# A change to a kernel

A Trainium2 kernel in raw Bass. Each change is traced through the code before it is run; then its result is given, and at the end why.

## The inputs

The reference program's inputs, by name, type and shape:

~~~text
x: float32 [8, 128, 256]
ctx_2048: float32 [8, 128, 256]
L0_attn_W_in: float32 [768, 256]
L0_attn_b_in: float32 [768]
L0_attn_W_out: float32 [256, 256]
L0_attn_b_out: float32 [256]
L0_xattn_W_fc: float32 [256, 256]
L0_xattn_b_fc: float32 [256]
L0_xattn_W_q: float32 [256, 256]
L0_xattn_b_q: float32 [256]
L0_xattn_W_k: float32 [256, 256]
L0_xattn_b_k: float32 [256]
L0_xattn_W_v: float32 [256, 256, 1, 1]
L0_xattn_b_v: float32 [256]
L0_ffn_gate_weight: float32 [64, 256]
L0_ffn_gate_up_weights: float32 [64, 256, 192]
L0_ffn_down_weights: float32 [64, 96, 256]
L1_attn_Wq: float32 [256, 256]
L1_attn_bq: float32 [256]
L1_attn_Wk: float32 [256, 256]
L1_attn_bk: float32 [256]
L1_attn_Wv: float32 [256, 256]
L1_attn_bv: float32 [256]
L1_attn_Wg: float32 [256, 256]
L1_attn_bg: float32 [256]
L1_attn_Wo: float32 [256, 256]
L1_attn_bo: float32 [256]
L1_xattn_Wq: float32 [512, 256]
L1_xattn_Wk: float32 [256, 64]
L1_xattn_Wv: float32 [256, 64]
L1_xattn_Wsk: float32 [256, 64]
L1_xattn_Wsv: float32 [256, 64]
L1_xattn_Wo: float32 [256, 256]
L1_ffn_router_weight: float32 [8, 256]
L1_ffn_gate_up_proj: float32 [8, 352, 256]
L1_ffn_down_proj: float32 [8, 256, 176]
L1_ffn_sh_gate_w: float32 [704, 256]
L1_ffn_sh_up_w: float32 [704, 256]
L1_ffn_sh_down_w: float32 [256, 704]
L1_ffn_shared_gate_w: float32 [1, 256]
~~~

## The kernel

This version passes the check below. Parts that the changes do not touch are left out, as marked.

~~~python
from contextlib import ExitStack
import numpy as np
import concourse.bass as bass
from concourse import mybir
F32 = mybir.dt.float32
F32R = mybir.dt.float32r
BF16 = mybir.dt.bfloat16
ALU = mybir.AluOpType
ACT = mybir.ActivationFunctionType
AX = mybir.AxisListType
P = 128
B = 8
T = B * P
D = 256
C = D // P
# ... lines 16 to 23 left out
UNITS_OF = {"C": E0 * I0, "F": E1 * I1 + ISH}
BLOCKS = {L: -(-n // P) for L, n in UNITS_OF.items()}
# ... lines 26 to 31 left out
def build(nc, a, out):
    ctx = ExitStack()
    with ctx:
        def sb(name, shape, dt=F32):
            return ctx.enter_context(nc.sbuf_tensor(name, shape, dt))
        sems = {}
        def S(name):
            if name not in sems:
                sems[name] = ctx.enter_context(nc.semaphore(name))
            return sems[name]
# ... lines 42 to 78 left out
            for n in names.split():
                weight(layer, n)
        braw = arena[0:96, filled["DE"]:filled["DE"] + 5 * D + P]
        filled["DE"] += 5 * D + P
        assert filled["DE"] <= arena.shape[1]
        loads["D"].append((braw, a["D_brow"]))
        gmask = const("E", "group_mask")
        smask = [const("E", f"smask{h}_bf16", BF16) for h in range(2)]
        tmask = [const("E", f"tmask{h}_bf16", BF16) for h in range(2)]
        refT = [sb(f"refT{u}", [P, C, P]) for u in range(4)]
        supT = [sb(f"supT{u}", [P, C, P]) for u in range(2)]
        qT = [sb(f"qT{u}", [P, C, P]) for u in range(2)]
        kbd = [sb(f"kbd{u}", [P, C, 8, P]) for u in range(2)]
        k2 = [m[:, 0, 0:2 * C, :].rearrange("p (c s) k -> p c s k", c=C) for m in kbd]
        bk2 = [sb(f"bk2{L}", [P, C, 2]) for L in "AB"]
        shared = [sb(f"shared{u}", [P, KV1 * G1 * P], F32R) for u in range(3)]
        qm = [m[:, :].rearrange("p (g h q) -> p g h q", g=KV1, h=2) for m in shared]
        kT = [[sb(f"kT{u}{t}", [P, 2 * P], F32R) for t in range(2)] for u in range(3)]
        vE = [sb(f"vE{u}", [P, 3 * KV1 * VW]) for u in range(3)]
        mcol = [sb(f"mcol{u}", [P, 32]) for u in range(2)]
        mhi = [sb(f"mhi{r}", [16, P], F32R) for r in range(2)]
        mlo = [sb(f"mlo{r}", [16, P], F32R) for r in range(2)]
        v = [sb(f"v{u}", [P, 2 * D]) for u in range(2)]
        e = [sb(f"e{u}", [P, 1024]) for u in range(2)]
        pT = [sb(f"pT{u}", [P, 1024]) for u in range(2)]
        mx = [sb(f"mx{u}", [P, 8]) for u in range(2)]
        v3 = [x[:, :].rearrange("p (h w) -> p h w", w=VW)[:, :, 0:DH0] for x in v]
        oT = sb("oT", [P, 2, HALF])
        rden = sb("rden", [P, 2, 16])
        an = sb("an", [P, D])
        aT = sb("aT", [P, C, P])
        xb = [sb(f"xb{u}", [P, D]) for u in range(2)]
        z1 = sb("zsum", [P, D])
        z = [sb(f"z{u}", [P, D]) for u in range(2)]
# ... lines 113 to 119 stand in the diff
        rstd = [sb(f"rstd{u}", [P, 1]) for u in range(2)]
        minus_half = sb("minus_half", [P, 4])
        ra = e[0][:, 512:1024]
        rb = e[1][:, 0:512]
        rr = e[1][:, 512:1024]
        rn = pT[0][:, 0:512]
        re = pT[0][:, 512:1024]
        f = [sb(f"f{u}", [P, 2 * D]) for u in range(2)]
        eg = [supT[u][:, :, :].rearrange("p c q -> p (c q)") for u in range(2)]
        qfT = qT[0]
        qst = [kbd[1][:, 0, 4 * t:4 * t + 4, :].rearrange("p h k -> p (h k)") for t in range(2)]
        flat = kbd[0][:, :, :, :].rearrange("p c h k -> p (c h k)").bitcast(F32R)
        qh, ql = flat[:, 0:D], flat[:, D:2 * D]
        kh, kl = flat[0:64, 2 * D:3 * D], flat[0:64, 3 * D:4 * D]
        gm = oT[:, 0, :].rearrange("p (n c k) -> p n c k", n=2, c=C)
        rows96 = shared[2][0:96, 0:5 * D + P]
        brow = shared[2][0:96, 0:5 * D]
        ones96 = shared[2][0:96, 5 * D:5 * D + P]
        den = sb("den", [P, 16])
        dinv = sb("dinv", [P, 16])
        r2 = sb("r2", [P, D])
        small = [m[:, :, :].rearrange("p c q -> p (c q)") for m in (qT[0], supT[0], supT[1])]
        ROUTE = {"B": dict(lg=pT[0][:, 0:512], rep=pT[0][:, 512:1024], msk=pT[1][:, 0:512], ex=pT[1][:, 512:1024],
                           em=oT[:, 1, :], cm=oT[:, 0, :]),
                 "E": dict(lg=small[0][:, 0:128], rep=small[1][:, 0:128], msk=small[1][:, 128:192],
                           ex=small[1][:, 192:256], em=small[2][:, 0:64], cm=small[2][:, 64:192])}
        RW = {"B": E0, "E": 16}
        NE = {"B": E0, "E": E1, "C": E0, "F": E1}
        top = sb("top", [P, B, 8])
        esum = sb("esum", [P, B])
        einv = sb("einv", [P, B])
        sg = sb("sg", [P, B])
        sg1 = sb("sg1", [P, B])
        cT = sb("cT", [64, T])
        XH, XL = (shared[0][:, k * C * T:(k + 1) * C * T].rearrange("p (c t) -> p c t", c=C) for k in range(2))
        WCOLS = C * 2 * P + D
        NW = 4
        wraw = [sb(f"wraw{k}", [P, WCOLS]) for k in range(NW)]
        wh, wl = ([shared[1][:, (2 * k + u) * WCOLS:(2 * k + u + 1) * WCOLS] for u in range(2)] for k in range(2))
        wbc = [kbd[k // 2][:, k % 2].rearrange("p h k -> p (h k)") for k in range(NW)]
        sgt = [e[u][:, 0:HALF] for u in range(2)]
        a1 = [e[u][:, HALF:2 * HALF] for u in range(2)]
# ... lines 162 to 167 stand in the diff
        shared_row = nc.dram_tensor("shared_row", [1, T], F32).ap()
        ps = ctx.enter_context(nc.psum_tensor("ps", [P, 8, HALF], F32))
        SC = ps[:, 0:4, :].rearrange("p r (c s k) -> p r c s k", c=C, s=2)
        PT = [ps[:, 4 + s, :] for s in range(2)]
        OB = ps[:, 6, :]
        MB = ps[:, 7, :]
        Y = ps[:, 0:4, :]
        GU = [[ps[:, 4 + 2 * t + s, :] for s in range(2)] for t in range(2)]
        def tok(b):
            return bass.ds(b * P, P)
        def bc(ap, axis, n):
            x = ap.unsqueeze(axis)
            shape = list(x.shape)
            shape[axis] = n
            return x.to_broadcast(shape)
        ORDER = "ABCDEF"
        def nb(L, n):
            return ORDER.index(L) * B + n
        def nh(L, n):
            return (L == "F") * 2 * BLOCKS["C"] + n
        def nm(L, per_block, n):
            return (L == "F") * per_block * BLOCKS["C"] + n
        def nt(L, k, n):
            return (L == "F") * 16 * (BLOCKS["C"] // NW - (k < 2)) + n
        BEFORE = {"B": "A", "C": "B", "D": "C", "E": "D", "F": "E"}
        NEXT_IS_MOE = ("B", "E")
        def loaded(eng, layer):
            eng.wait_ge(S(f"{layer}_loaded"), 16 * len(loads[layer]))
        def settle(eng):
            eng.sem_inc(S("settled"), 1)
        def before_done(eng, L):
            if L in BEFORE:
                p = BEFORE[L]
                eng.wait_ge(S("xt"), nb(L, 1))
# ... lines 202 to 217 left out
        def moe_loads(sp, L):
# ... lines 219 to 226 left out
            for k in range(NW):
                weights(k, k)
            for k in range(ahead):
                sp.wait_ge(S("m_wl"), nm(L, 2, 2 * k + 2))
                settle(sp)
                weights(NW + k, k)
# ... lines 233 to 242 left out
            for k in range(2, NW):
# ... lines 244 to 252 left out
            def refill(j, k):
                done = (j - 1) * (2 * NW) + 2 * k + 2
                if not first(j - 1) or k >= ahead:
                    sp.wait_ge(S("m_wl"), nm(L, 2, done))
                    settle(sp)
                    weights(j * NW + k, k)
                sp.wait_ge(S("m_a2"), nm(L, 2, done))
                settle(sp)
                token_weights(j * NW + k, k)
            for k in range(NW):
                refill(1, k)
            if L == "C":
                for M in ("D", "E"):
                    for t, src in loads[M]:
                        sp.dma_start(t[tuple(slice(None) for _ in t.shape)], src).then_inc(S(f"{M}_loaded"), 16)
            with sp.Fori(2, BLOCKS[L] // NW) as j:
                for k in range(NW):
                    refill(j, k)
            for k in range(BLOCKS[L] % NW):
                refill(BLOCKS[L] // NW, k)
        @block.sync
        def _(sp):
            sp.sem_inc(S("z"), 1)
            sp.sem_inc(S("xt"), 1)
            def load_weights(L):
                for t, src in loads[L]:
                    sp.dma_start(t[tuple(slice(None) for _ in t.shape)], src).then_inc(S(f"{L}_loaded"), 16)
# ... lines 280 to 303 left out
            def maxima_rows(b, r):
                for n, (part, have) in enumerate(((mhi, "E_mhi"), (mlo, "E_mlo"))):
# ... lines 306 to 312 left out
            for t in range(B + 1):
                ep, es = at(t), at(t - 1)
                if ep is not None:
                    spread_queries(ep, 0, False)
                    spread_queries(ep, 0, True)
                    spread_queries(ep, 1, True)
                    spread_keys(ep, 0)
                    spread_queries(ep, 1, False)
                if es is not None:
                    maxima_rows(es, 0)
                if ep is not None:
                    spread_keys(ep, 1)
# ... lines 325 to 342 left out
        def pe_keep_pace(pe, bank, n):
            for _ in range(n):
                pe.matmul(ps[:, bank, :], ident16[:, :], bc(ident16[:, :], 1, 4), start=True, stop=True,
                          skip_group_check=True)
        def pe_self_cross(pe):
            def sup_context(i):
                L, b = item(i)
                if i == B:
                    loaded(pe, "B")
# ... lines 352 to 362 left out
            def project_keys(i):
# ... lines 364 to 368 left out
                if i == 2:
                    loaded(pe, "A3")
                pe_T(pe, PT[0][:, D:2 * D], W[L, "wk"], sources(i)[1]).then_inc(S("kps"), 1)
            def project_values(i):
# ... lines 373 to 377 left out
                else:
                    loaded(pe, "A1")
# ... lines 380 to 386 left out
            def scores(i):
                L, b = item(i)
                if i == 0:
                    loaded(pe, "A2")
# ... lines 391 to 400 left out
                for c in range(C):
                    for r in range(4):
                        lo = slice(32 * r, 32 * r + 32)
                        mm = pe.matmul(ps[:, r, c * D:(c + 1) * D], qT[i % 2][lo, c, :], k2[i % 2][lo, c],
                                       start=(L == "B"), stop=True, tile_position=(32 * r, 0), skip_group_check=True)
# ... lines 406 to 469 left out
            loaded(pe, "A0")
            for t in range(2 * B + 5):
# ... lines 472 to 489 left out
                if t == 2 * B + 1:
                    pe.wait_ge(S("v"), 2 * B)
                    pe_keep_pace(pe, 5, 5)
                elif t == 2 * B + 2:
                    pe_keep_pace(pe, 5, 3)
# ... lines 495 to 502 left out
                if t == 2 * B + 1:
                    pe_keep_pace(pe, 6, 3)
                if lv:
                    second_transposes(t - 2, 0)
                if t == 2 * B + 2:
                    pe_keep_pace(pe, 5, 4)
                elif t == 2 * B + 4:
                    pe_gate_up(pe, "C", 0, 0, 0, (1,))
                    pe_keep_pace(pe, 6, 4)
# ... lines 512 to 531 left out
        def pe_linear_cross(pe):
            def project(b):
# ... lines 534 to 537 left out
                for n, w in ((0, "wqk"), (1, "wgv")) if b < B - 1 else ((1, "wgv"), (0, "wqk")):
# ... lines 539 to 541 left out
                    pe.matmul(ps[:, n, :], ones96[:, :], brow[:, n * HALF:(n + 1) * HALF], start=True, stop=False)
# ... lines 543 to 545 left out
            def sums(b):
# ... lines 547 to 556 left out
                for n, rows in enumerate((P // 2, P)):
# ... lines 558 to 564 left out
            def numerators(b):
                if b > 0:
                    pe.wait_ge(S("D_an"), b)
                if b < 2:
                    pe_keep_pace(pe, 5, 3)
# ... lines 570 to 584 left out
            def linear_project(b):
# ... lines 586 to 588 left out
                pe.matmul(y_, ones96[:, :], brow[:, 2 * HALF:], start=True, stop=False)
# ... lines 590 to 628 left out
            def queries(b):
# ... lines 630 to 635 left out
                for half in range(2):
                    cols = slice(half * P, (half + 1) * P)
                    for k in range(2 * C):
                        src = (CTXT if k < C else XT)[:, k % C, tok(b)]
                        mm = pe.matmul(PROJ[:, cols], W["E", "wq"][:, k, cols], src,
# ... lines 641 to 661 left out
            def scores(b, k):
# ... lines 663 to 667 left out
                if b == 0 and k == 0:
                    pe.wait_ge(S("D_v"), B)
                    pe.wait_ge(S("D_qf"), B)
                    pe_keep_pace(pe, 1, 6)
# ... lines 672 to 674 left out
                if b == 0 and k >= 3:
                    pe_keep_pace(pe, 3, 2)
# ... lines 677 to 731 left out
                                  bc(tmask[1][:, :].rearrange("p (n q) -> p n q", n=2), 2, 4), start=True, stop=False,
                                  skip_group_check=True)
                    for i in range(2):
                        mm = pe.matmul(bank[:, i * D:(i + 1) * D], k_[t][0:KM, (1 - i) * P:(2 - i) * P], q_[0:KM, g, 1],
                                       start=False, stop=True, skip_group_check=True)
                mm.then_inc(S("E_sts"), 1)
            def values(b, r):
                n0 = b * STEPS + 6 * r
                v_ = ring(b)[2]
                pe.wait_ge(S("E_exp"), n0 + 6)
                if b == 0 and r == 0:
                    pe.wait_ge(S("z"), nb("D", B + 1))
                else:
                    pe.wait_ge(S("E_ot"), 2 * b + r)
                for tile_ in range(3):
                    for i in range(4):
                        g, lo = 4 * r + i, 32 * i
                        if tile_ == 0:
                            p_ = PRING[(n0 + 3 * (i // 2)) % 8][:, (i % 2) * D:(i % 2 + 1) * D]
                        else:
                            p_ = PRING[(n0 + 3 * (i // 2) + 1 + i % 2) % 8][:, (tile_ - 1) * D:tile_ * D]
                        at_ = (tile_ * KV1 + g) * VW
                        mm = pe.matmul(OBK[lo:lo + VW, (tile_ > 0) * D:(tile_ > 0) * D + D], v_[:, at_:at_ + VW], p_,
                                       start=(tile_ < 2), stop=(tile_ != 1), tile_position=(0, lo),
                                       skip_group_check=True)
                mm.then_inc(S("E_pv"), 1)
            def out_rows(b, r):
                pe.wait_ge(S("E_ot"), 2 * b + r + 1)
                if r == 0:
                    pe.wait_ge(S("xt"), nb("E", b + 1))
                else:
                    pe.wait_ge(S("E_an"), 2 * b + 1)
                for j in range(G1):
                    mm = pe.transpose(MB[:, j * P:(j + 1) * P], oT[:, r, (j % 2 * 2 + j // 2) * P:(j % 2 * 2 + j // 2 + 1) * P], ident[:, :])
# ... lines 766 to 772 stand in the diff
                if at(t - 5) is not None:
                    linear_x_T(t - 5)
                if at(t - 3) is not None:
                    linear_out_T(t - 3)
                if t == B - 1:
                    loaded(pe, "E")
                    queries(0)
                if at(t) is not None:
                    project(t)
                else:
                    keys_values(0)
                if t == 0:
                    pe_expert_x_T(pe, 1)
                elif t == 1:
                    pe.wait_ge(S("xt"), nb("D", 1))
                if at(t - 1) is not None:
                    sums(t - 1)
                if at(t - 3) is not None:
                    linear_project(t - 3)
            for t in range(B + 1, 2 * B + 2):
                dn, do, dx = at(t - 2), at(t - 3), LATE.get(t, ())
                ep, es, ev, ef, el = (at(t - B - n) for n in range(5))
                for k in range(STEPS):
                    if k == 0 and dn is not None:
                        numerators(dn)
                    if k % 3 == 0 and k // 3 < len(dx):
                        linear_x_T(dx[k // 3])
                    if k == 0 and do is not None:
                        linear_out_T(do)
                    if es is not None:
                        scores(es, k)
                    if k == 4 and ef is not None:
                        out_rows(ef, 0)
                    if k == 4 and ep is not None:
                        keys_values(ep)
                    if k == 6 and ef is not None:
                        out_rows(ef, 1)
# ... lines 810 to 815 left out
                    if k == 1 and ef is not None:
                        values(ef, 1)
                    if k == 1 and el is not None:
                        x_T(el)
                    if k == 1 and ep is not None:
                        queries(ep)
                    if k == 2 and do is not None:
                        linear_project(do)
                    if k == 8 and ef is not None:
                        out_T(ef)
                    if k == 8 and ev is not None:
                        values(ev, 0)
                    if k == 9 and ef is not None:
                        out_project(ef)
# ... lines 830 to 834 left out
            pe_keep_pace(pe, 2, 3)
# ... lines 836 to 846 left out
            pe_keep_pace(pe, 2, 4)
# ... lines 848 to 864 left out
        def pe_token_weights(pe, L, x, h):
            pe.wait_ge(S(f"{BEFORE[L]}_cT"), h + 1)
            if (x, h) == (0, 1):
                pe.wait_ge(S(f"{BEFORE[L]}_lgm"), 2)
            cols = slice(x * P, (x + 1) * P) if L == "C" else slice(0, P)
            pe.matmul(ps[:, SPREAD[x, h], :], sel[L][:, cols], cT[0:NE[L], h * HALF:(h + 1) * HALF],
                      start=True, stop=True).then_inc(S("m_sel"), 1)
        def pe_gate_up(pe, L, x, u, t, parts=(0, 1)):
            if t == 0:
                pe.wait_ge(S("m_wl"), nm(L, 2, x * 2 + 1))
            if first(x):
                pe.wait_ge(S(f"{BEFORE[L]}_xl"), 4 * t + 4)
            else:
                pe.wait_ge(S("m_a1"), nm(L, 2, x * 2 + t - 1))
            for s in parts:
                i = 0
                for w, xx in ((wh, XH), (wl, XH), (wh, XL)):
                    for c in range(C):
                        mm = pe.matmul(GU[t][s], w[u][:, (c * 2 + s) * P:(c * 2 + s + 1) * P],
                                       xx[:, c, t * HALF:(t + 1) * HALF], start=(i == 0), stop=(i == 5))
                        i += 1
                mm.then_inc(S("m_gu"), 1)
        def pe_expert_x_T(pe, h):
            for b in range(4 * h, 4 * h + 4):
                if b in (2, 3):
                    pe.wait_ge(S("rows23"), b - 1)
                else:
                    pe.wait_ge(S("xn"), nb("C", b + 1))
                for c in range(C):
                    mm = pe.transpose(ps[:, 4 * h + 2 * c, (b % 4) * P:(b % 4 + 1) * P],
                                      X[:, b, c * P:(c + 1) * P], ident[:, :])
                mm.then_inc(S("xtr"), 1)
        def pe_moe(pe, L):
            n = BLOCKS[L]
            def gate_up(x, u, t):
                pe_gate_up(pe, L, x, u, t)
# ... lines 901 to 913 stand in the diff
            pe_token_weights(pe, L, 1, 0)
            pe_gate_up(pe, L, 0, 0, 1, (0,))
            pe_combine_T(pe, BEFORE[L], 1)
            pe_gate_up(pe, L, 0, 0, 1, (1,))
            pe_token_weights(pe, L, 0, 1)
            pe_token_weights(pe, L, 1, 1)
            gate_up(1, 1, 0)
            pe.wait_ge(S("m_spread"), 4 * (L == "F") + 2)
            down(0, 0, 0)
            gate_up(1, 1, 1)
            before_done(pe, L)
            pe.wait_ge(S("m_spread"), 4 * (L == "F") + 4)
            down(0, 0, 1)
            for t in range(2):
                gate_up(2, 0, t)
                down(1, 1, t)
            with pe.Fori(1, (n - 1) // 2) as j:
                for s in range(2):
                    for t in range(2):
                        gate_up(j * 2 + 1 + s, 1 - s, t)
                        down(j * 2 + s, s, t)
            if n % 2 == 0:
                for t in range(2):
                    gate_up(n - 1, 1, t)
                    down(n - 2, 0, t)
            for t in range(2):
                down(n - 1, (n - 1) % 2, t)
            if L == "C":
                pe_keep_pace(pe, 7, 4)
            for b in range(B):
                if b % 4 == 0:
                    pe.wait_ge(S("m_yt"), (L == "F") * 2 * C + b // 2 + 2)
                for c in range(C):
                    at = (b % 2) * D + c * P
                    mm = pe.transpose(ps[:, 4 + b // 2, at:at + P], ysb[c][:, b * P:(b + 1) * P], ident[:, :])
                mm.then_inc(S("y"), 1)
            if L == "C":
                pe_keep_pace(pe, 3, 18)
                pe_expert_x_T(pe, 0)
                pe_keep_pace(pe, 3, 5)
# ... lines 954 to 966 left out
        def act_self_cross(act):
# ... lines 968 to 982 left out
            def queries(i):
                L, b = item(i)
                act.wait_ge(S("qps"), i + 1)
                if i == 0:
                    loaded(act, "A1")
# ... lines 988 to 1021 left out
            loaded(act, "A0")
            for t in range(2 * B + 5):
# ... lines 1024 to 1034 left out
                if lc == "B":
                    if t == B:
                        loaded(act, "B")
# ... lines 1038 to 1054 left out
        def act_linear_cross(act):
# ... lines 1056 to 1149 left out
            loaded(act, "D")
            for t in range(B + 1):
# ... lines 1152 to 1155 left out
                if t == B - 1:
                    loaded(act, "E")
# ... lines 1158 to 1169 left out
            for t in range(B + 1, 2 * B + 2):
                do, dx = at(t - 3), LATE.get(t, ())
                ep, es, ev, ef, el = (at(t - B - n) for n in range(5))
                for k in range(STEPS):
# ... lines 1174 to 1183 left out
                    if k == 1 and ef is not None:
                        outputs(ef, 1)
                    if k == 1 and ep is not None:
                        high_queries(ep)
# ... lines 1188 to 1191 left out
                    if k == 3 and ep is not None:
                        high_keys(ep)
                    if k == 4 and ep is not None:
                        values_copy(ep)
                    if k == 5 and es is not None:
                        high_maxima(es, 0)
                    if k == 6 and ef is not None:
                        out_T(ef)
                    if k == 8 and ev is not None:
                        outputs(ev, 0)
                    if k >= 10 and ep is not None:
                        masks(ep, k - 10)
# ... lines 1204 to 1216 left out
        def act_exponentials(act, L, h):
            n_e, half = NE[L], slice(4 * h, 4 * h + 4)
# ... lines 1219 to 1237 left out
        def act_moe(act, L):
            n = BLOCKS[L]
# ... lines 1240 to 1244 left out
            def high(x, t):
# ... lines 1246 to 1248 left out
                act.activation(ah[t][:, :], a2[t], ACT.Copy).then_inc(S("ah"), 1)
# ... lines 1250 to 1270 left out
            def normalized(batches, have):
                for b in batches:
                    act.activation(X[:, b, :], zsb[b // 4][:, (b % 4) * D:(b % 4 + 1) * D], ACT.Identity,
                                   scale=rstd8[:, b:b + 1], bias=shift8[:, b:b + 1]).then_inc(S(have), 1)
# ... lines 1275 to 1294 left out
        def dve_self_cross(dve):
            def masked_biases(n):
                L = "AB"[n]
                loaded(dve, "A0" if L == "A" else L)
# ... lines 1299 to 1305 left out
            def subtract(i, u):
# ... lines 1307 to 1310 left out
                dve.tensor_tensor(e[u][:, :].rearrange("p (h k) -> p h k", h=8), s3, bc(mx[u][:, :], 2, P),
                                  ALU.subtract).then_inc(S("sub"), 1)
            def values(i):
# ... lines 1314 to 1316 left out
                if i == 0:
                    loaded(dve, "A1")
# ... lines 1319 to 1348 left out
            def statistics(i):
                L, b = item(i)
                dve_stats(dve, L, b, i % 2)
            def normalized(i):
# ... lines 1353 to 1355 left out
                dve.tensor_scalar(X[:, b, :], z[i % 2][:, :], agg[i % 2][:, 0:1], rstd[i % 2][:, :],
                                  ALU.subtract, ALU.mult).then_inc(S("xn"), 1)
            masked_biases(0)
            choose = Router(dve, "B")
            for t in range(2 * B + 5):
# ... lines 1361 to 1369 left out
                if ls:
                    subtract(t - 2, 1)
                if ly:
                    statistics(t - 4)
# ... lines 1374 to 1377 left out
                if lp:
                    maxima(t - 1, 0)
                    subtract(t - 1, 0)
# ... lines 1381 to 1390 left out
        def dve_linear_cross(dve):
# ... lines 1392 to 1395 left out
                dve.tensor_tensor(ra[:, :], ps[:, 0, :], W["D", "cos"][:, :], ALU.mult).then_inc(S("D_ra"), 1)
                dve.tensor_tensor(rb3[:, :, 0], qk3[:, :, 1], W["D", "sin_lo"][:, :], ALU.mult).then_inc(S("D_rb"), 1)
                dve.tensor_tensor(rb3[:, :, 1], qk3[:, :, 0], W["D", "sin_hi"][:, :], ALU.mult).then_inc(S("D_rb"), 1)
# ... lines 1399 to 1401 left out
                    dve.wait_ge(S("D_rn"), b)
                dve.tensor_tensor(rr[:, :], ra[:, :], rb[:, :], ALU.add).then_inc(S("D_rr"), 1)
            def linear_features(b):
                dve.wait_ge(S("D_re"), b + 1)
                dve.scalar_tensor_tensor(f[b % 2][:, :], rr[:, :], 0.0, re[:, :], ALU.max, ALU.add)\
                    .then_inc(S("D_f"), 1)
            def linear_masks(b):
                dve.wait_ge(S("D_gmps"), b + 1)
                if b > 0:
                    dve.wait_ge(S("D_num"), b)
                dve.tensor_tensor(oT[:, 0, :].rearrange("p (m k) -> p m k", k=P),
                                  ps[:, 3, :].rearrange("p (m k) -> p m k", k=P),
                                  bc(W["D", "blocks"][:, :], 1, 2 * C), ALU.mult).then_inc(S("D_gm"), 1)
            def linear_out(b):
                dve.wait_ge(S("D_num"), b + 1)
                num = ps[:, 4:6, 0:D].rearrange("p r (m w) -> p r m w", w=VW)
                two = [x[:, :].rearrange("p (r m w) -> p r m w", r=2, w=DH0) for x in (r2, an)]
                den2 = den[:, :].rearrange("p (r m) -> p r m", r=2)
                dve.tensor_scalar(den2, num[:, :, :, DH0], 1e-6, 2.0, ALU.add, ALU.mult).then_inc(S("D_div"), 1)
                dve.wait_ge(S("D_div"), 3 * b + 1)
                dve.reciprocal(dinv[:, :], den[:, :]).then_inc(S("D_div"), 1)
                dve.wait_ge(S("D_div"), 3 * b + 2)
                dve.wait_ge(S("D_eg"), b + 1)
                dve.scalar_tensor_tensor(r2[:, :].rearrange("p (h w) -> p h w", w=DH0),
                                         eg[b % 2][:, :].rearrange("p (h w) -> p h w", w=DH0), 1.0,
                                         bc(dinv[:, :], 2, DH0), ALU.add, ALU.mult).then_inc(S("D_div"), 1)
                dve.wait_ge(S("D_div"), 3 * b + 3)
                if b > 0:
                    dve.wait_ge(S("D_atr"), b)
                dve.tensor_tensor(two[1], num[:, :, :, 0:DH0], two[0], ALU.mult).then_inc(S("D_an"), 1)
            def linear_residual(b):
                dve.wait_ge(S("y"), nb("D", b + 1))
                dve.tensor_tensor(z[b % 2][:, :], ps[:, 6, 0:D], X[:, b, :], ALU.add).then_inc(S("z"), 1)
                dve_stats(dve, "D", b, b % 2)
# ... lines 1436 to 1441 stand in the diff
                dve.wait_ge(S("rstd"), nb(L, b + 1))
                dve.tensor_scalar(X[:, b, :], z[u][:, :], agg[u][:, 0:1], rstd[u][:, :], ALU.subtract, ALU.mult)\
                    .then_inc(S("xn"), 1)
            def low_queries(b):
                dve.wait_ge(S("E_qh"), b + 1)
                if b > 0:
                    dve.wait_ge(S("E_q0st"), b * 96)
                    dve.wait_ge(S("E_q1st"), b * 96)
                dve.tensor_tensor(ql.rearrange("p (h c q) -> p c h q", h=2, c=2),
                                  PROJ[:, 0:D].rearrange("p (c h q) -> p c h q", c=2, h=2),
                                  qh.bitcast(F32).rearrange("p (h c q) -> p c h q", h=2, c=2), ALU.subtract)\
                    .then_inc(S("E_ql"), 1)
            def low_keys(b):
                dve.wait_ge(S("E_kh"), b + 1)
                dve.wait_ge(S("E_v"), b + 1)
                if b > 0:
                    dve.wait_ge(S("E_k0st"), b * 48)
                    dve.wait_ge(S("E_k1st"), b * 48)
                dve.tensor_tensor(kl[:, :], PROJ[0:64, 0:2 * P], kh.bitcast(F32), ALU.subtract)\
                    .then_inc(S("E_kl"), 1)
            def masks(b, g):
                dve.wait_ge(S("E_q0st"), b * 96 + 96)
                if b == 2:
                    dve.wait_ge(S("y"), nb("D", B))
                dve.tensor_tensor(ring(b)[0][0:96, g:g + 2].rearrange("p g h q -> p g (h q)"),
                                  bc(qst[0][0:96, :], 1, 2), bc(gmask[:, g:g + 2], 2, HALF),
                                  ALU.mult).then_inc(S("E_qm"), 1)
            def reduce(b, k):
                n, g0 = b * STEPS + k, 2 * (k // 3)
                dve.wait_ge(S("E_sps"), n + 1)
                if b >= 2 and k % 6 == 0:
                    dve.wait_ge(S("E_mps"), 2 * (b - 2) + k // 6 + 1)
                m4 = mcol[b % 2][:, :].rearrange("p (g h o) -> p g h o", g=KV1, h=2)
                if k % 3 == 0:
# ... lines 1476 to 1486 left out
            def low_maxima(b, r):
# ... lines 1488 to 1490 left out
                dve.tensor_tensor(mlo[r][:, :], PROJ[0:16, 0:P], mhi[r][:, :].bitcast(F32), ALU.subtract)\
# ... lines 1492 to 1504 left out
            loaded(dve, "D")
            for t in range(B + 1):
# ... lines 1507 to 1511 left out
                    linear_out(t - 2)
                if t == B - 1:
                    loaded(dve, "E")
                    low_queries(0)
                if at(t) is not None:
                    rotary(t)
                else:
                    low_keys(0)
                if at(t - 1) is not None:
                    linear_masks(t - 1)
                if at(t - 4) is not None:
                    normalized("D", t - 4)
            masks(0, 0)
            for t in range(B + 1, 2 * B + 2):
                dn, do = at(t - 2), at(t - 3)
                ep, es, ev, ef, el = (at(t - B - n) for n in range(5))
                if t == B + 1:
                    linear_residual(t - 4)
                for k in range(STEPS):
                    if es is not None:
                        reduce(es, k)
                    if k == 1 and dn is not None:
                        linear_out(dn)
                    if k == 0 and ev is not None:
                        low_maxima(ev, 1)
                    if k == 0 and el is not None:
                        normalized("E", el)
                    if k == 1 and t == B + 1:
                        normalized("D", t - 4)
                    if k == 1 and es is not None:
                        masks(es, 2)
                    if k == 2 and ep is not None:
                        low_queries(ep)
                    if k == 4 and ef is not None:
# ... lines 1546 to 1552 stand in the diff
                    if k == 7 and ep is not None:
                        masks(ep, 0)
                    if k == 8 and es is not None:
                        low_maxima(es, 0)
                    if k == 8 and do is not None:
# ... lines 1558 to 1569 stand in the diff
            choose.maxima(1)
            choose.masks(1)
            choose.weights(1)
        class Router:
            def __init__(self, dve, L):
                self.dve, self.L, self.done = dve, L, 0
                self.k = TOP0 if L == "B" else TOP1
                self.lg, self.rep, self.cm = (ROUTE[L][n].rearrange("p (b n) -> p b n", n=RW[L]) for n in ("lg", "rep", "cm"))
                self.msk, self.ex, self.em = (ROUTE[L][n].rearrange("p (b n) -> p b n", n=NE[L]) for n in ("msk", "ex", "em"))
            def then(self, ins):
                self.done += 1
                ins.then_inc(S(f"{self.L}_route"), 1)
                self.dve.wait_ge(S(f"{self.L}_route"), self.done)
            def maxima(self, h):
                dve, L, lg, n_e, half = self.dve, self.L, self.lg, NE[self.L], slice(4 * h, 4 * h + 4)
                lps = ps[:, h, 0:4 * RW[L]].rearrange("p (b n) -> p b n", n=RW[L])
                dve.wait_ge(S(f"{L}_lgps"), 4 * h + 4)
                if L == "E":
                    dve.memset(lg[:, half, n_e:15], SENT)
                    dve.tensor_copy(lg[:, half, 15:16], lps[:, :, 15:16])
                self.then(dve.tensor_copy(lg[:, half, 0:n_e], lps[:, :, 0:n_e]))
                for b in range(4 * h, 4 * h + 4):
                    ins = dve.max(top[:, b, :], lg[:, b, 0:n_e])
                self.then(ins)
                dve.tensor_tensor(self.ex[:, half], lg[:, half, 0:n_e], bc(top[:, half, 0], 2, n_e), ALU.subtract)\
                   .then_inc(S(f"{L}_lgm"), 1)
            def masks(self, h):
                dve, L, lg, n_e, half = self.dve, self.L, self.lg, NE[self.L], slice(4 * h, 4 * h + 4)
                if self.k < 8:
                    dve.wait_ge(S(f"{L}_lgm"), h + 1)
                    self.then(dve.memset(top[:, half, self.k:8], SENT))
                for b in range(4 * h, 4 * h + 4):
                    ins = dve.match_replace(self.rep[:, b, :], top[:, b, :], lg[:, b, :], -SENT)
                self.then(ins)
                self.then(dve.tensor_tensor(self.msk[:, half], self.rep[:, half, 0:n_e], lg[:, half, 0:n_e], ALU.not_equal))
            def weights(self, h):
                dve, L, n_e, half = self.dve, self.L, NE[self.L], slice(4 * h, 4 * h + 4)
# ... lines 1607 to 1617 left out
        def dve_moe(dve, L):
            def step(x, k, t, j):
                g = x * 2 + t
                dve.wait_ge(S("silu"), nh(L, g + 1))
# ... lines 1622 to 1632 left out
                dve.wait_ge(S("ah"), nh(L, g + 1))
                dve.tensor_tensor(al[t][:, :], a2[t], ah[t][:, :].bitcast(F32), ALU.subtract)\
                   .then_inc(S("al"), 1)
            for k in range(NW):
                for t in range(2):
                    step(k, k, t, 0)
            with dve.Fori(1, BLOCKS[L] // NW) as j:
                for k in range(NW):
                    for t in range(2):
                        step(j * NW + k, k, t, j)
            j = BLOCKS[L] // NW
            for k in range(BLOCKS[L] % NW):
                for t in range(2):
                    step(j * NW + k, k, t, j)
# ... lines 1647 to 1672 left out
            def normalized(batches, have):
                for b in batches:
                    dve.tensor_scalar(X[:, b, :], zsb[b // 4][:, (b % 4) * D:(b % 4 + 1) * D], agg8[:, b, 0:1],
                                      rstd8[:, b:b + 1], ALU.subtract, ALU.mult).then_inc(S(have), 1)
            def shifts(h):
                half = slice(4 * h, 4 * h + 4)
                dve.wait_ge(S("rstd"), nb(L, 4 * h + 4))
                dve.scalar_tensor_tensor(shift8[:, half], agg8[:, half, 0], -1.0, rstd8[:, half], ALU.mult, ALU.mult)\
                   .then_inc(S("shift"), 4)
            def roots_beside_variances():
                v_, p_, t0, t1 = (newton8[:, n, 0:4] for n in range(4))
                n0 = nb(L, 0) * 5
                def statistics(b):
                    dve.wait_ge(S("z"), nb(L, b // 2 * 2 + 3))
                    dve.bn_stats(stats8[:, b, :], zsb[1][:, (b % 4) * D:(b % 4 + 1) * D]).then_inc(S("stats"), 1)
                dve.wait_ge(S("newton"), n0 + 8)
                dve.tensor_tensor(t0, p_, p_, ALU.mult).then_inc(S("newton"), 4)
                statistics(4)
                dve.wait_ge(S("newton"), n0 + 12)
                dve.scalar_tensor_tensor(t1, v_, -0.5, t0, ALU.mult, ALU.mult).then_inc(S("newton"), 8)
                statistics(5)
# ... lines 1694 to 1698 left out
                statistics(6)
                if L == "F":
                    shifts(0)
                statistics(7)
# ... lines 1703 to 1744 left out
        def pool_self_cross(pool):
            def residual(i):
                L, b = item(i)
                if L == "A" and b == 0:
                    loaded(pool, "A2")
                if L == "A" and b == 2:
                    loaded(pool, "A3")
                if L == "B" and b == 0:
                    loaded(pool, "B")
# ... lines 1754 to 1770 left out
                pool_rstd(pool, L, b, t % 2)
                if t in (5, 7):
                    pool_split(pool, "C", (t - 5) // 2, (t - 5) // 2, (t - 5) // 2, 0)
                if t >= B + 5:
                    pool_low_tokens(pool, "B", t - B - 5)
            for b in range(5, B):
                pool_low_tokens(pool, "B", b)
        def pool_linear_cross(pool):
            def alibi_rows():
                for u in range(3):
                    pool.dma_start(shared[u][96:KR, :], a["E_qrow"].bitcast(F32R)).then_inc(S("alibi_rows"), 16)
                    for t in range(2):
                        pool.dma_start(kT[u][t][96:KM], a["E_krow"].bitcast(F32R))\
                            .then_inc(S("alibi_rows"), 16)
            def one_columns():
                for u in range(3):
                    pool.memset(vE[u][:, :], 0.0).then_inc(S("E_vone"), 1)
                pool.wait_ge(S("E_vone"), 3)
                for u in range(3):
                    pool.memset(vE[u][:, :].rearrange("p (h w) -> p h w", w=VW)[:, :, DH1:DH1 + 1], 1.0)\
                        .then_inc(S("E_vone"), 1)
            before_done(pool, "D")
            alibi_rows()
            one_columns()
            for t in range(4, B + 4):
                pool_rstd(pool, "D", t - 4, t % 2)
            for b in range(B):
                pool_rstd(pool, "E", b, b % 2)
                if b == 5:
                    for n in range(4):
                        pool_low_tokens(pool, "E", n)
                if b == 6:
                    pool.wait_ge(S("E_sts"), B * STEPS)
                    settle(pool)
# ... lines 1805 to 1817 stand in the diff
                .then_inc(S(f"{L}_xl"), 1)
        def pool_split(pool, L, x, u, k, j):
            pool.wait_ge(S(f"m_w{k}"), nm(L, 4, j * 16 + 16))
            settle(pool)
            for h, (lo, hi) in enumerate(((0, 4 * P), (4 * P, WCOLS))):
                if not (isinstance(x, int) and x < 2):
                    pool.wait_ge(S("m_down") if h else S("m_gu"),
                                 nm(L, 2, x * 2 - 2) if h else nm(L, 4, x * 4 - 4))
                    settle(pool)
                pool.tensor_copy(wh[u][:, lo:hi], wraw[k][:, lo:hi]).then_inc(S("m_wh"), 1)
                pool.wait_ge(S("m_wh"), nm(L, 2, x * 2 + h + 1))
                pool.tensor_tensor(wl[u][:, lo:hi], wraw[k][:, lo:hi], wh[u][:, lo:hi].bitcast(F32),
                                   ALU.subtract).then_inc(S("m_wl"), 1)
        def pool_moe(pool, L):
            n = BLOCKS[L]
            def split(x, u, k, j):
                pool_split(pool, L, x, u, k, j)
            for k in range(2 if L == "C" else 1, NW):
                split(k, k % 2, k, 0)
            with pool.Fori(1, n // NW - (L == "C")) as j:
# ... lines 1838 to 1846 stand in the diff
                four = slice(4 * h, 4 * h + 4)
                pool.wait_ge(S("newton"), nb(L, 4 * h) * 5 + 4)
                settle(pool)
                pool.tensor_tensor(newton8[:, 1, four], newton8[:, 0, four], minus_half[:, 0:4], ALU.pow)\
                    .then_inc(S("newton"), 4)
        @block.gpsimd
        def _(pool):
            pool.memset(minus_half[:, :], -0.5).then_inc(S("half"), 1)
            pool.wait_ge(S("half"), 1)
            pool_self_cross(pool)
            pool_moe(pool, "C")
            pool_linear_cross(pool)
            pool_moe(pool, "F")
def constants():
    def bf16(x):
        return (np.ascontiguousarray(x, np.float32).view(np.uint32) >> 16).astype(np.uint16)
    big = np.float32(-1e30)
    q, k = np.arange(P)[:, None], np.arange(P)[None, :]
    c = {}
    c["head_mask"] = (np.arange(P)[:, None] % 32 // DH0 == np.arange(2)[None, :]).astype(np.float32)
    causal = np.where(k > q, big, np.float32(0))
    c["causal0_bf16"], c["causal1_bf16"] = bf16(causal), bf16(np.roll(causal, 64, 0))
    def window(q, tokens, width):
        delta = q[:, None] - tokens[None, :]
        return np.where((delta >= 0) & (delta < width), np.float32(0), big)
    early, late, every = np.arange(64), 64 + np.arange(64), np.arange(P)
    turned = np.concatenate([late, early])
    rows = np.concatenate([window(early, early, 32), window(early, early, 64)], 1)
    c["smask0_bf16"] = bf16(np.concatenate([rows] * 2))
    rows = np.concatenate([window(late, turned, 32), window(late, every, 64)], 1)
    c["smask1_bf16"] = bf16(np.concatenate([rows] * 2))
    c["tmask0_bf16"] = bf16(np.concatenate([window(early, early, 32), window(early, early, 64)], 1).T)
    c["tmask1_bf16"] = bf16(np.concatenate([window(late, every, 64).T, window(late, turned, 32).T], 1))
    c["ident"] = np.eye(P, dtype=np.float32)
# ... lines 1881 to 1902 left out
    one = 0 * pos + 1
# ... lines 1904 to 1906 left out
def kernel(**inputs):
# ... lines 1908 to 1914 left out
    def cols(b):
# ... lines 1916 to 1922 left out
    def blocks(layer, gu, down):
        nb = BLOCKS[layer]
# ... lines 1925 to 1934 left out
    d["A_bq"], d["A_bk"], d["A_bv"] = cols(b[:D]), cols(b[D:2 * D]), spread(b[2 * D:])
    d["A_wo"], d["A_bo"] = chunks(n["L0_attn_W_out"].T), spread(n["L0_attn_b_out"])
    p = "L0_xattn_"
    d["B_wfc"], d["B_bfc"] = chunks(n[p + "W_fc"].T), cols(n[p + "b_fc"])
    d["B_wq"], d["B_bq"] = chunks(n[p + "W_q"].T), cols(n[p + "b_q"])
    d["B_wk"], d["B_bk"] = chunks(n[p + "W_k"].T), cols(n[p + "b_k"])
# ... lines 1941 to 1975 left out
~~~

## The check

Each version is built for the chip and then run in the instruction-level simulator with its race detector on. The run must end, and the outputs must be finite and agree with the reference within bounds. A version can fail by a data race, a semaphore race, a deadlock, NaN or inf, wrong values, a read of memory that it has not written, or a refusal by the build. The simulator fills memory that was never written with NaN and refuses most reads of bytes that still belong to an earlier tile.

## Change 1, to the kernel above

~~~diff
--- before.py
+++ after.py
@@ -113,7 +113,6 @@
         stats = sb("stats", [P, 6])
         agg = [sb(f"agg{u}", [P, 2]) for u in range(2)]
         newton8 = sb("newton8", [P, 5, 8])
-        shift8 = sb("shift8", [P, B])
         stats8 = sb("stats8", [P, B, 6])
         agg8 = sb("agg8", [P, B, 2])
         rstd8 = sb("rstd8", [P, B])
@@ -162,6 +161,7 @@
         a2 = [pT[u][:, 0:HALF] for u in range(2)]
         ah = [shared[1][:, 4 * WCOLS + u * HALF:4 * WCOLS + (u + 1) * HALF] for u in range(2)]
         al = [sb(f"al{u}", [P, HALF], F32R) for u in range(2)]
+        shift8 = sb("shift8", [P, B])
         ysb = e
         zsb = pT
         combine = {L: nc.dram_tensor(f"combine_{L}", [BLOCKS[L] * P // RUN[L], T], F32).ap() for L in "CF"}
@@ -766,7 +766,7 @@
                 mm.then_inc(S("E_otr"), 1)
             loaded(pe, "D")
             pe.wait_ge(S("xt"), nb("C", 5))
-            pe.wait_ge(S("brow"), 2)
+            pe.wait_ge(S("brow"), 4)
             for t in range(B + 1):
                 if at(t - 2) is not None:
                     numerators(t - 2)
@@ -901,13 +901,15 @@
             def down(x, u, t):
                 if t == 0:
                     pe.wait_ge(S("m_wl"), nm(L, 2, x * 2 + 2))
-                pe.wait_ge(S("al"), nh(L, x * 2 + t + 1))
-                for m in range(C):
-                    for i, (w, x_) in enumerate(((wh, ah), (wl, ah), (wh, al))):
+                pe.wait_ge(S("ah"), nh(L, x * 2 + t + 1))
+                for i, (w, x_) in enumerate(((wh, ah), (wl, ah), (wh, al))):
+                    if i == 2:
+                        pe.wait_ge(S("al"), nh(L, x * 2 + t + 1))
+                    for m in range(C):
                         mm = pe.matmul(Y[:, 2 * m + t, :], w[u][:, (4 + m) * P:(5 + m) * P],
                                        x_[t][:, :], start=(first(x) and i == 0), stop=False, skip_group_check=True)
                 mm.then_inc(S("m_down"), 1)
-            pe_keep_pace(pe, 6, 3) if L == "C" else None
+            pe_keep_pace(pe, 6, 6) if L == "C" else None
             pe_combine_T(pe, BEFORE[L], 0)
             pe_logits(pe, BEFORE[L], (B - 1,))
             pe_token_weights(pe, L, 0, 0)
@@ -1436,6 +1438,7 @@
             def residual(b):
                 dve.wait_ge(S("y"), nb("E", b + 1))
                 dve.tensor_tensor(z[b % 2][:, :], MB[:, D:2 * D], X[:, b, :], ALU.add).then_inc(S("z"), 1)
+            def statistics(b):
                 dve_stats(dve, "E", b, b % 2)
             def normalized(L, b):
                 u = b % 2
@@ -1546,7 +1549,7 @@
                         normalize(ef, 0)
                     if k == 4 and do is not None:
                         linear_residual(do)
-                    if k == 4 and ep is not None:
+                    if k == 5 and ep is not None:
                         low_keys(ep)
                     if k == 6 and ef is not None:
                         normalize(ef, 1)
@@ -1558,12 +1561,15 @@
                         normalized("D", do)
                     if k == 9 and ef is not None:
                         residual(ef)
+                    if k == 10 and ef is not None:
+                        statistics(ef)
             choose = Router(dve, "E")
             normalize(B - 1, 0)
             normalized("E", B - 2)
             choose.maxima(0)
             normalize(B - 1, 1)
             residual(B - 1)
+            statistics(B - 1)
             choose.masks(0)
             choose.weights(0)
             normalized("E", B - 1)
@@ -1805,13 +1811,18 @@
                     pool_split(pool, "F", 0, 0, 0, 0)
             for b in range(4, B):
                 pool_low_tokens(pool, "E", b)
-        def pool_biases(pool):
-            loaded(pool, "D")
-            pool.tensor_copy(rows96, braw[:, :]).then_inc(S("brow"), 1)
-            pool.wait_ge(S("brow"), 1)
-            pool.tensor_tensor(brow[32:33, :], braw[32:33, 0:5 * D], brow[32:33, :].bitcast(F32), ALU.subtract)\
-                .then_inc(S("brow"), 1)
-            pool.wait_ge(S("brow"), 2)
+        def pool_biases(pool, n):
+            pool.wait_ge(S("m_wl"), 2 * (BLOCKS["C"] - NW + n + 1))
+            if n < 2:
+                if n == 0:
+                    loaded(pool, "D")
+                cols = slice(n * 704, n * 704 + 704)
+                pool.tensor_copy(rows96[:, cols], braw[:, cols]).then_inc(S("brow"), 1)
+            else:
+                cols = slice((n - 2) * 640, (n - 2) * 640 + 640)
+                pool.tensor_tensor(brow[32:33, cols], braw[32:33, cols], brow[32:33, cols].bitcast(F32), ALU.subtract)\
+                    .then_inc(S("brow"), 1)
+            pool.wait_ge(S("brow"), n + 1)
         def pool_low_tokens(pool, L, b):
             pool.wait_ge(S(f"{L}_xh"), b + 1)
             pool.tensor_tensor(XL[:, :, tok(b)], XT[:, :, tok(b)], XH[:, :, tok(b)].bitcast(F32), ALU.subtract)\
@@ -1838,9 +1849,9 @@
                 for k in range(NW):
                     split(j * NW + k, k % 2, k, j)
             if L == "C":
-                pool_biases(pool)
                 for k in range(NW):
                     split(n - NW + k, k % 2, k, n // NW - 1)
+                    pool_biases(pool, k)
             for k in range(n % NW):
                 split(n // NW * NW + k, k % 2, k, n // NW)
             for h in range(2):
~~~

### Trace

1. Hunks in order.
- `shift8` is declared after `al` instead of after `newton8`: same name, shape and 32 bytes per partition.
- PE waits for `brow` at 4 instead of 2.
- `down` waits on `ah`, loops i outside m, and waits on `al` only at i == 2. It touches Y banks 0 to 3, wh, wl, ah, al and `m_down`.
- `pe_keep_pace` on bank 6 for L == "C" goes from 3 to 6.
- Layer E `residual` is split in two. `statistics(ef)` comes at k == 10, and in the tail right after `residual(B - 1)`.
- DVE `low_keys(ep)` moves from k == 4 to k == 5.
- `pool_biases` becomes four pieces, one after each of the last NW splits. It touches shared[2] rows 0 to 95, braw, `brow` and `m_wl`.

2. `shift8`. Uses are in `act_moe` and `dve_moe`, closures called after the whole body of declarations. The total does not grow. Its writer `shifts` and its readers address it by name, so the new place changes only addresses. Nothing fails here.

3. `down`, accumulation. Does the loop interchange break a group? For x=0, t=0 the order is i=0: bank 0 start, bank 2 start; i=1: bank 0, bank 2; i=2: bank 0, bank 2. Each start clears one bank's bits, as the Trainium skill's PSUM page says the zero region is one 2 KiB bank, and the two m use different banks (`2 * m + t`). For t=1 the banks are 1 and 3. Each bank gets its start first and then five adds across the two weights and al. For x≥1, start is False as before. Values agree up to the same order per bank: wh·ah, wl·ah, wh·al.

4. `down`, data. `ah[t]` is written by ACT: `act.activation(ah[t][:, :], a2[t], ACT.Copy).then_inc(S("ah"), 1)`. Step g = 2x+t brings `ah` to nh(g+1), which is the number PE waits for. With x=0, t=1 that is 2; for a middle trip x=5, t=0 it is 11; in F the offset is 2·BLOCKS["C"] on both sides. DVE reads ah for al at the same time as PE reads it, and these two SBUF reads do not conflict. al[t] is read only from i == 2, after `pe.wait_ge(S("al"), nh(L, x * 2 + t + 1))`.

5. Reuse of ah and al. `m_down` is still on the last matmul, now m=1, i=2, after every read of ah, wl and al, since PE matmuls complete in program order. Any reuse wait on `m_down` therefore covers the same reads. The reuse wait of `high` is in lines left out, but it guarded the same buffer before and its count is unchanged. DVE writes al after `dve.wait_ge(S("ah"), ...)`, and that also stands.

6. Did the old `al` wait order anything else for banks 0 to 3? `down(0,0,0)` writes banks 0 and 2. DVE's earlier router reads of banks 0 and 1 precede its step for g=0 in DVE order, ACT's ah comes after a2 of that step, and `m_spread` at 2 is still awaited. Only the al instruction itself lies between ah and al for one step, and it touches no PSUM. The edge is preserved.

7. Keep pace 3 → 6. These matmuls write bank 6 with start and stop; three more sit beside three that already wrote the same bytes on the same in-order engine, with no wait between. The next user of that bank in the printed code, `pe_gate_up(pe, L, 0, 0, 1, (0,))`, starts afresh with i == 0. There is no new partner.

8. `pool_biases` counts. split(n-NW+k) brings `m_wl` to 2(n-NW+k+1). The piece waits `2 * (BLOCKS["C"] - NW + n + 1)`: for n=0, 2N-6; for n=3, 2N. Both equal what the preceding split reaches, and the increments are Pool's own. No cycle.

9. Coverage. 5D+P = 1408 = 2·704, and 5D = 1280 = 2·640. Piece 0 copies columns 0..703, piece 1 copies 704..1407, including ones96 at 1280..1407. Piece 2 subtracts on 0..639 at row 32, piece 3 on 640..1279, which needs both copies. `pool.wait_ge(S("brow"), n + 1)` holds 2 before piece 2 begins. Each increment is 1, so the total is 4 and PE's wait for 4 meets exactly the end. PE's layer D matmuls read brow only after it. Operands are SBUF only, start partitions 0 and 32, so Pool may use them.

10. Buffers over the later time. shared[2] is not among the MoE's shared[0] (XH, XL) and shared[1] (wh, wl, ah). braw lies in its own arena columns of "DE". D loads are issued by SP before its Fori, so `loaded(pool, "D")` at n == 0 cannot wait on Pool's later splits. Any other wait on `brow` in left-out lines is unknown.

11. Statistics. Does z[b%2] survive from k == 9 to k == 10? Between them DVE runs only `reduce(es, 10)`, which writes mcol. The next E residual is a full t later and uses the other z. `normalized("E", el)` at k == 0 of the next t needs the rstd of that b, and stats at k == 10 come before it. D residuals end at t = 2B-6+... ; corrected: do = t-3 exists only up to t = 10, while ef starts at t = 11, so the order of `z` and `stats` increments is unchanged. In the tail the pair remains adjacent.

12. `low_keys` at k == 5. It waits for `E_kh` and `E_v` at b+1, from ACT at k == 3 and 4. PE emits `keys_values(ep)` at k == 4 after scores(es,4), and scores(es,5) is what `reduce(es,5)` needs. Could PE stand on `E_kl` before scores(es,5)? The only printed PE work between those is `out_rows(ef, 0)`, on MB, and `keys_values`. So no printed cycle appears. ACT's `high_maxima(es, 0)` at k == 5 depends on a PE transpose that needs reduce 5, issued just before `low_keys`.

13. Does another access to PROJ lose its order? `kl` reads `PROJ[0:64, 0:2 * P]`, and the row-0 maxima of es later land in `PROJ[0:16, 0:P]`. Before, `low_keys` preceded `reduce(es,5)` on DVE; now it follows it. If the PE transpose waited only for reduce 5, the order would be lost. Its waits are in lines left out, so this stays open: with an explicit wait on `E_kl` it is closed. `queries(ep)` of the next t comes later than low_maxima(es,0) at k == 8, which follows `low_keys` on DVE.

14. Weighing. The down interchange, the four brow pieces and the statistics split close mostly on printed lines. The riskiest is the later read of PROJ by `low_keys` against the maxima transpose, whose PE wait is not printed; a fault there would be a data race. For the new early read of ah, the closing line is `pe.wait_ge(S("ah"), nh(L, x * 2 + t + 1))`. The forecast is a pass, with a data race as the leading alternative.

Verdict before the run: it passes the check (chance of passing: 77 in 100).

### Result

The version passed the check.

## Why change 1 passed

A near version failed with a data race:

~~~text
RaceCondition: Serialization hazard (Pool instruction with Q7 core 2 reading SBUF partitions 32-47 then Pool instruction with Q7 core 0 reading SBUF partitions 32-47): the earlier instruction is Pool instruction #320 and engine Pool is only synchronized with Pool instructions through #319 when the current instruction issues; two Q7 cores both reading, or both writing, the same 16 SBUF partitions at the same time can corrupt data and hang the Pool engine (seen on trn2 hardware). Make the Pool engine wait for the earlier instruction's completion before it issues the current one.
Earlier instruction:
[cut]
~~~

From that version to this one:

~~~diff
--- before.py
+++ after.py
@@ -1813,4 +1813,5 @@
                 pool_low_tokens(pool, "E", b)
         def pool_biases(pool, n):
+            pool.wait_ge(S("m_wl"), 2 * (BLOCKS["C"] - NW + n + 1))
             if n < 2:
                 if n == 0:
@@ -1819,8 +1820,8 @@
                 pool.tensor_copy(rows96[:, cols], braw[:, cols]).then_inc(S("brow"), 1)
             else:
-                pool.wait_ge(S("brow"), 2)
                 cols = slice((n - 2) * 640, (n - 2) * 640 + 640)
                 pool.tensor_tensor(brow[32:33, cols], braw[32:33, cols], brow[32:33, cols].bitcast(F32), ALU.subtract)\
                     .then_inc(S("brow"), 1)
+            pool.wait_ge(S("brow"), n + 1)
         def pool_low_tokens(pool, L, b):
             pool.wait_ge(S(f"{L}_xh"), b + 1)
~~~

The place that could most easily break is Pool's order around pieces 2 and 3 of `pool_biases`. `split` ends with a `tensor_tensor` on all 128 partitions, where core 2 reads partitions 32-47. The next instruction then reads `braw[32:33, cols]` and `brow[32:33, cols]`. Its operand starts at partition 32, so core 0 serves it.

The near version waited only for `brow` at 2 there, which says nothing about the subtract that increments `m_wl`. Its message names this shape: core 2, then core 0, both reading partitions 32-47, with Pool synchronized only through #319. The pair is likely the last `wl` subtract (#320) and piece 2.

`pool.wait_ge(S("m_wl"), 2 * (BLOCKS["C"] - NW + n + 1))` closes it. Its value is exactly what the preceding split reaches, from 2N-6 at n=0 to 2N at n=3, with N = `BLOCKS["C"]`.

The trailing `pool.wait_ge(S("brow"), n + 1)` covers the other direction, before the next split's `tensor_copy` from partition 0. That direction alone was not run.

The core-overlap rule comes from the message. The GPSIMD page adds that consecutive Pool instructions are no barrier between cores. The old kernel was protected by its waits for `brow` at 1 and at 2 around the subtract.

On a chip. No chip run of this version is shown, and a pass in the simulator leaves that open.

The trace in hindsight. The forecast was right. Steps 8 and 9 carry the decisive part: the `m_wl` values match and `brow` is awaited after each piece. They read these only as counts, cycles and coverage. "start partitions 0 and 32, so Pool may use them" tests legality, never two cores on partitions 32-47, so the real risk went unexamined and step 14 ranked another place as riskiest.

Step 3 is false: "then five adds". Each bank `2 * m + t` gets three matmuls at x=0, one start and two adds.

Steps 5, 12 and 13 rested partly on left-out lines. The pass settles, for the simulator only, the open doubt in step 13 about `low_keys` and the maxima transpose in PROJ.

To carry over. When a Pool instruction starting at a nonzero partition is placed between Pool instructions starting at 0, check for a completion wait on each neighbour, before and after, even where the data are unrelated.
